# A change to a kernel

A Trainium2 kernel in Tile for eight cores. Each change is traced through the code before it is run; then its result is given, and at the end why.

## The inputs

From the reference program:

~~~python
kernel_name = 'mk_adj_ffn_d1_adj_r2_2343b5'
~~~

The reference program's inputs, by name, type and shape, before any split over the cores:

~~~text
x: bfloat16 [2048, 512]
adj: bfloat16 [2048, 2048]
L0_gnn_W: bfloat16 [8, 512, 64]
L0_gnn_a1: bfloat16 [8, 64]
L0_gnn_a2: bfloat16 [8, 64]
L0_gnn_W1: bfloat16 [256, 512]
L0_gnn_b1: bfloat16 [256]
L0_gnn_W2: bfloat16 [128, 256]
L0_gnn_b2: bfloat16 [128]
L0_gnn_W3: bfloat16 [256, 128]
L0_gnn_b3: bfloat16 [256]
L0_gnn_W4: bfloat16 [512, 256]
L0_gnn_b4: bfloat16 [512]
L0_ffn_gate_W: bfloat16 [512, 8]
L0_ffn_gate_b: bfloat16 [8]
L0_ffn_expert_W: bfloat16 [8, 512, 512]
L0_ffn_expert_b: bfloat16 [8, 512]
~~~

## The kernel

This version passes the check below. Lines that stand in the diff are not repeated here, as marked.

~~~python
import numpy as np
import ml_dtypes
from concourse import mybir
from concourse.replica_groups import get_cc_xor_peer_info
BF = mybir.dt.bfloat16
F32 = mybir.dt.float32
ALU = mybir.AluOpType
AF = mybir.ActivationFunctionType
AX = mybir.AxisListType
ENG = mybir.EngineType
GROUPS = [list(range(8))]
N, F, H, D = 2048, 512, 8, 64
R = 256
def input_shard_spec():
    rows = ("core_a", "core_b", "hbm")
    return {"x": (rows, None), "adj": (rows, None)}
def kernel(tc, ins, outs):
    nc = tc.nc
    out = outs[0]
    with tc.sbuf_pool(name="sb", bufs=1) as sb:
        body(tc, nc, ins, out, sb)
NOSYNC = mybir.DependencyClass.NoSync
# ... lines 23 to 77 stand in the diff
    nc = tc.nc
    with tc.manual_schedule(), tc.sbuf_pool(name="sb", bufs=1) as sb:
        body(tc, nc, ins, outs[0], sb)
def body(tc, nc, ins, out, sb):
    with tc.sbuf_pool(name="fr", bufs=1) as fr:
        env = front(tc, nc, ins, sb, fr)
    rest(tc, nc, out, sb, env)
def front(tc, nc, ins, sb, fr):
    V, A, P, T = nc.vector, nc.scalar, nc.gpsimd, nc.tensor
    def load(name, shape, src, eng=None, dt=BF, pool=None):
# ... lines 88 to 115 stand in the diff
    V.memset(neg1[:], -1.0)
    ones1 = sb.tile([1, 128], BF, name="ones1")
    V.memset(ones1[:], 1.0)
    ones128 = sb.tile([128, 128], BF, name="ones128")
    V.memset(ones128[:], 1.0)
    ones512 = fr.tile([128, 512], BF, name="ones512")
    V.memset(ones512[:], 1.0)
    wpad = sb.tile([128, 2, 2, 128], BF, name="wpad")
# ... lines 124 to 131 stand in the diff
    rs = sb.tile([128, 2], F32, name="l1rs")
    xcT = sb.tile([128, 4, R], BF, name="xcT")
    adjT = sb.tile([128, 16, R], BF, name="adjT")
    W1T = sb.tile([128, 4, 256], BF, name="W1T")
    W2T = sb.tile([128, 2, 128], BF, name="W2T")
    W3T = sb.tile([128, 256], BF, name="W3T")
    W4T = sb.tile([128, 2, 512], BF, name="W4T")
    whb = fr.tile([128, 2, H, D], BF, name="whb")
    dsr = sb.tile([128, 2, 2, 8], F32, name="dsr")
    dss = sb.tile([128, 2, 2, 8], F32, name="dss")
    ed = sb.tile([128, 2, 8], F32, name="ed")
    edr = sb.tile([128, 2, 8], F32, name="edr")
    g = sb.tile([128, 16], F32, name="g")
    X = [sb.tile([128, H, D + 1], BF, name=f"X{t}") for t in range(2)]
    Xa = [sb.tile([128, 8, H, D + 1], BF, name=f"Xa{t}") for t in range(2)]
    ga = sb.tile([128, 8, 16], F32, name="ga")
    wz = sb.tile([128, 512], BF, name="wz")
    gT = sb.tile([128, 16, 128], BF, name="gT")
    wb = sb.tile([128, H, R], BF, name="wb")
    xb = sb.tile([128, 2, F], F32, name="xb")
# ... lines 152 to 169 stand in the diff
        for t in range(2):
            V.bn_stats(out=st[:, t], in_=x[:, t])
            V.bn_aggr(out=mv[:, t], in_=st[:, t])
            V.tensor_scalar(out=xc[:, t], in0=x[:, t], scalar1=mv[:, t, 0:1], scalar2=None, op0=ALU.subtract)
            tposes([xcv[:, t, :, k] for k in range(4)], xcT[:, :, t * 128:(t + 1) * 128], A.copy)
        V.tensor_scalar(out=rs[:], in0=mv[:, :, 1], scalar1=1e-5, scalar2=None, op0=ALU.add)
        P.tensor_tensor(out=rs[:], in0=rs[:], in1=hf[:, 0:2], op=ALU.pow)
        for t in range(2):
            m = ps.tile([128, H, D], F32, name="pm", bufs=4)
# ... lines 179 to 193 stand in the diff
                                                remote_sem=cc.sems[0], repeat="R p f -> S p R f")
            i1 = cc.remote_dma_broadcast_einops(Xa[1][:].rearrange("p r h d -> p r (h d)"), X[1][:].rearrange("p h d -> p (h d)"),
                                                remote_sem=cc.sems[2], repeat="R p f -> S p R f")
            trig = cc.last_trigger
            cc.wait_inc(cc.sems[1], ig, acquire=[ga[:]])
            cc.wait_inc(cc.sems[0], i0, acquire=[Xa[0][:]])
            cc.wait_inc(cc.sems[2], i1, acquire=[Xa[1][:]])
        eW = sb.tile([128, 8, 4, F], BF, name="eW")
# ... lines 202 to 246 stand in the diff
            T.matmul(po[it][:, b, c0:c1], lhsT, rhs, start=((it, b) not in started), stop=last, skip_group_check=True)
            started.add((it, b))
# ... lines 249 to 257 stand in the diff
                             func=AF.Relu, bias=neg1[:])
            elif what == "ts":
                M[j] = at.tile([128, H, R], BF, name="M", bufs=4)
                for h in range(H):
                    V.tensor_scalar(out=M[j][:, h], in0=wb[:, h], scalar1=ga[:, r, t * 8 + h:t * 8 + h + 1], scalar2=1.0,
                                    op0=ALU.mult, op1=ALU.max)
            elif what == "mask":
                PP[j] = at.tile([128, H, R], BF, name="P", bufs=5)
                (P if eng == "p" else V).tensor_tensor(out=PP[j][:], in0=M[j][:], in1=adjT[:, j].unsqueeze(1).broadcast_to([128, H, R]), op=ALU.mult)
            elif what == "E":
                for it in range(2):
                    for b in range(2):
                        acc(it, b, adjT[:, j, it * 128:(it + 1) * 128], Xa[t][:, r, 4 * b:4 * b + 4], 0, 260, False)
            elif what == "main":
                for it in range(2):
                    for h in range(H):
                        b = h // 4
# ... lines 275 to 293 stand in the diff
    h2 = sb.tile([128, R], BF, name="h2")
    h3 = sb.tile([128, 2, R], BF, name="h3")
    x1 = sb.tile([128, 2, F], F32, name="x1")
    xm = sb.tile([128, 2, F], BF, name="xm")
    xmv = xm[:].rearrange("p t (f k) -> p t f k", k=4)
    xmT = sb.tile([128, 4, R], BF, name="xmT")
    st2 = sb.tile([128, 2, 6], F32, name="l2st")
    mv2 = sb.tile([128, 2, 2], F32, name="l2mv")
    rs2 = sb.tile([128, 2], F32, name="l2rs")
    cb = sb.tile([128, 2, 8], F32, name="cb")
    cT = sb.tile([8, 2, 128], BF, name="cT")
# ... lines 305 to 324 stand in the diff
                T.matmul(pm[:, 0:128], W2T[:, k], h1[:, k, TS[t]], start=(k == 0), stop=(k == 1))
            A.activation(out=h2[:, TS[t]], in_=pm[:, 0:128], func=AF.Relu, bias=bcol[:, 2:3])
        def s_3(t):
# ... lines 328 to 450 stand in the diff
~~~

## The check

Each version is built for the chip and then run in the instruction-level simulator with its race detector on. The run must end, and the outputs must be finite and agree with the reference within bounds. A version can fail by a data race, a semaphore race, a deadlock, NaN or inf, wrong values, a read of memory that it has not written, or a refusal by the build. The simulator fills memory that was never written with NaN and refuses most reads of bytes that still belong to an earlier tile. Tile gives a tile its slot at its first write; tiles of one tag take their slots in the order in which the code first writes them, while other ready work may be reordered; a deadlock over slots is found when the kernel is built.

## Change 1, to the kernel above

~~~diff
--- before.py
+++ after.py
@@ -23,55 +23,42 @@
 SYNC = mybir.DependencyClass.Sync
 def after(tc, inst, dep, why):
     tc.add_manual_dep(inst.ins, dep.ins.name, mybir.DependencyInfo(SYNC, mybir.DependencyReason.DATA), reason=why)
-def plan(order):
-    ev = []
-    act = dve = pool = 0.6
-    queue = list(order)
-    z_free = 0.0
-    masks = []
-    done = {}
-    kind = {}
-    total = 22.0
+def plan(order, nb, npool):
+    ev, done, masks = [], {}, []
+    act, dve, pool = 0.0, 0.8, 1.5
+    queue, b, p = list(order), 0, 0
     while queue or masks:
-        if queue and act <= dve + 0.2 and len(masks) < 3:
+        due = sorted(m for m in masks if m[0] <= max(dve, act))
+        if due or not queue:
+            t, j = sorted(masks)[0]
+            masks.remove((t, j))
+            if p < npool and pool <= max(dve, t) + 1.0:
+                p += 1
+                st = max(pool, t + 0.1)
+                pool = st + 4.05
+                done[j] = pool
+                ev.append((st, "mask", j, "p"))
+            else:
+                st = max(dve, t + 0.1)
+                dve = st + 1.2
+                done[j] = dve
+                ev.append((st, "mask", j, "v"))
+        elif b < nb and act <= dve:
             j = queue.pop(0)
-            kind[j] = "B"
-            zt = max(z_free, act - 0.5)
-            ev.append((zt, "z", j, None))
-            st = max(act, zt + 0.6)
-            act = st + 1.85
-            z_free = act
-            ev.append((st, "relu", j, None))
-            ev.append((zt + 0.1, "E", j, None))
+            b += 1
+            ev.append((act, "z", j, None))
+            ev.append((act + 0.01, "E", j, None))
+            ev.append((act + 0.6, "relu", j, None))
+            act += 2.45
             masks.append((act, j))
-            continue
-        ready = [m for m in masks if m[0] <= max(dve, pool)] or (masks if not queue else [])
-        if ready and pool <= dve and pool + 4.2 < total and ready[0][0] <= pool + 1.0:
-            t, j = ready[0]
-            masks.remove(ready[0])
-            st = max(pool, t + 0.1)
-            pool = st + 4.1
-            ev.append((st, "mask", j, "p"))
-            done[j] = pool
-            continue
-        ready = [m for m in masks if m[0] <= dve] or (masks if not queue else [])
-        if ready:
-            t, j = ready[0]
-            masks.remove(ready[0])
-            st = max(dve, t + 0.1)
-            dve = st + 1.2
-            ev.append((st, "mask", j, "v"))
-            done[j] = dve
-            continue
-        if queue:
+        else:
             j = queue.pop(0)
-            kind[j] = "C"
             ev.append((dve, "ts", j, None))
             ev.append((dve + 1.6, "mask", j, "v"))
             dve += 2.8
             done[j] = dve
     for j, t in done.items():
-        ev.append((t + 0.15, "main", j, None))
+        ev.append((t + 0.2, "main", j, None))
     ev.sort(key=lambda e: e[0])
     return ev
 def kernel(tc, ins, outs):
@@ -88,28 +75,31 @@
         t = (pool or sb).tile(shape, dt, name=name)
         (eng or nc.sync).dma_start(out=t[:], in_=src)
         return t
-    x = load("x", [128, 2, F], ins["x"].rearrange("(t p) f -> p t f", p=128))
+    x = sb.tile([128, 2, F], BF, name="x")
+    nc.sync.dma_start(out=x[:, 0], in_=ins["x"][0:128])
+    nc.scalar.dma_start(out=x[:, 1], in_=ins["x"][128:256])
     W = load("W", [128, H, 4, D], ins["L0_gnn_W"].rearrange("h (p k) d -> p h k d", p=128), A, pool=fr)
     ident_d = nc.inline_tensor(np.eye(128).astype(ml_dtypes.bfloat16), name="ident_c")
     ident = load("ident", [128, 128], ident_d[:])
     a2 = load("a2", [128, H, D], ins["L0_gnn_a2"][:, :].unsqueeze(0).broadcast_to([128, H, D]), pool=fr)
     a1 = load("a1", [128, H, D], ins["L0_gnn_a1"][:, :].unsqueeze(0).broadcast_to([128, H, D]), pool=fr)
     adj = load("adj", [128, 2, N], ins["adj"].rearrange("(t p) j -> p t j", p=128), pool=fr)
-    W1 = load("W1", [128, 2, 512], ins["L0_gnn_W1"].rearrange("(t p) f -> p t f", p=128), pool=fr)
-    W2 = load("W2", [128, 256], ins["L0_gnn_W2"][:, :], pool=fr)
-    W3 = load("W3", [128, 2, 128], ins["L0_gnn_W3"].rearrange("(t p) f -> p t f", p=128), pool=fr)
-    W4 = load("W4", [128, 4, 256], ins["L0_gnn_W4"].rearrange("(t p) f -> p t f", p=128), pool=fr)
+    W1 = load("W1", [128, 2, 512], ins["L0_gnn_W1"].rearrange("(t p) f -> p t f", p=128))
+    W2 = load("W2", [128, 256], ins["L0_gnn_W2"][:, :])
+    W3 = load("W3", [128, 2, 128], ins["L0_gnn_W3"].rearrange("(t p) f -> p t f", p=128))
+    W4 = load("W4", [128, 4, 256], ins["L0_gnn_W4"].rearrange("(t p) f -> p t f", p=128))
     b4 = load("b4", [128, F], ins["L0_gnn_b4"][:].unsqueeze(0).broadcast_to([128, F]))
     bcol = sb.tile([128, 5], BF, name="bcol")
     nc.sync.dma_start(out=bcol[:, 0:2], in_=ins["L0_gnn_b1"].rearrange("(t p) -> p t", p=128))
     nc.sync.dma_start(out=bcol[:, 2:3], in_=ins["L0_gnn_b2"].rearrange("(t p) -> p t", p=128))
     nc.sync.dma_start(out=bcol[:, 3:5], in_=ins["L0_gnn_b3"].rearrange("(t p) -> p t", p=128))
+    bcf = sb.tile([128, 5], F32, name="bcf")
     gW = load("gW", [128, 4, 8], ins["L0_ffn_gate_W"].rearrange("(p k) e -> p k e", p=128))
     gb = load("gb", [1, 8], ins["L0_ffn_gate_b"][:].unsqueeze(0))
     eb = load("eb", [8, F], ins["L0_ffn_expert_b"][:, :])
     tri_d = nc.inline_tensor(np.broadcast_to(np.tril(np.ones((8, 8)), -1), (128, 8, 8)).astype(np.float32).copy(), name="tri_c")
     tri = load("tri", [128, 8, 8], tri_d[:], dt=F32)
-    fin = [sb.tile([128, 8, F], BF, name=f"fin{t}") for t in range(2)]
+    fin = [sb.tile([128, 8, n], BF, name=f"fin{n}_{i}") for i, n in enumerate((F, F // 2, F // 2))]
     hf = sb.tile([128, 2], F32, name="hf")
     V.memset(hf[:], -0.5)
     neg1 = sb.tile([128, 1], F32, name="neg1")
@@ -124,8 +114,8 @@
     V.memset(wpad[:], 0.0)
     gpad = fr.tile([128, 16, 128], BF, name="gpad")
     V.memset(gpad[:], 0.0)
-    V.memset(fin[0][:], 0.0)
     P.memset(fin[1][:], 0.0)
+    P.memset(fin[2][:], 0.0)
     xc = sb.tile([128, 2, F], BF, name="xc")
     st = sb.tile([128, 2, 6], F32, name="l1st")
     mv = sb.tile([128, 2, 2], F32, name="l1mv")
@@ -152,18 +142,21 @@
     xcv = xc[:].rearrange("p t (f k) -> p t f k", k=4)
     with tc.psum_pool(name="ps", bufs=1) as ps:
         def tposes(jobs, dst, copy):
-            pt = ps.tile([128, len(jobs) * 128], BF, name="pt", bufs=4)
+            pt = ps.tile([128, 1024], BF, name="pt", bufs=4)[:, 0:len(jobs) * 128]
             for q, src in enumerate(jobs):
                 T.transpose(pt[:, q * 128:(q + 1) * 128], src, ident[:])
-            copy(out=dst, in_=pt[:])
-        def group(gg, copy):
-            tposes([msk[:, it, (4 * gg + q) * 128:(4 * gg + q + 1) * 128] for q in range(4) for it in range(2)],
-                   adjT[:, 4 * gg:4 * gg + 4], copy)
-        def proj(t, s, a):
-            pr = fr.tile([128, H, D], BF, name="prod", bufs=2)
-            V.tensor_tensor(out=pr[:], in0=whb[:, t], in1=a[:], op=ALU.mult)
-            V.tensor_reduce(out=dsr[:, t, s], in_=pr[:], axis=AX.X, op=ALU.add)
-            V.tensor_scalar(out=dss[:, t, s], in0=dsr[:, t, s], scalar1=rs[:, t:t + 1], scalar2=None, op0=ALU.mult)
+            copy(out=dst, in_=pt)
+        order = [2 * r + t for t in range(2) for r in range(8)]
+        def group(gg):
+            pt = ps.tile([128, 4, R], BF, name="pt", bufs=4)
+            for q in range(4):
+                j = order[4 * gg + q]
+                for it in range(2):
+                    T.transpose(pt[:, q, it * 128:(it + 1) * 128], adj[:, it, j * 128:(j + 1) * 128], ident[:])
+            return pt
+        def group_out(gg, pt):
+            j = order[4 * gg]
+            V.tensor_scalar(out=adjT[:, j:j + 7:2], in0=pt[:], scalar1=0.0, scalar2=None, op0=ALU.is_gt)
         warm = ps.tile([128, 512], F32, name="pm", bufs=4)
         for _ in range(11):
             T.matmul(warm[:], ones128[:], ones512[:], start=True, stop=True)
@@ -179,15 +172,35 @@
             for k in range(4):
                 T.matmul(m[:], xcT[:, k, t * 128:(t + 1) * 128], W[:, :, k], start=(k == 0), stop=(k == 3))
             A.copy(out=whb[:, t], in_=m[:])
-        proj(0, 0, a2)
-        A.activation(out=ed[:, 0], in_=dss[:, 0, 0], func=AF.Exp)
-        proj(1, 0, a2)
-        A.activation(out=ed[:, 1], in_=dss[:, 1, 0], func=AF.Exp)
+        adjp = [group(gg) for gg in range(4)]
+        prod = fr.tile([128, 2, 2, H, D], BF, name="prod")
+        for t in range(2):
+            P.tensor_tensor(out=prod[:, t, 1], in0=whb[:, t], in1=a1[:], op=ALU.mult)
+        P.memset(fin[0][:], 0.0)
+        for t in range(2):
+            V.tensor_tensor(out=prod[:, t, 0], in0=whb[:, t], in1=a2[:], op=ALU.mult)
+            V.tensor_reduce(out=dsr[:, t, 0], in_=prod[:, t, 0], axis=AX.X, op=ALU.add)
+        for t in range(2):
+            V.tensor_scalar(out=dss[:, t, 0], in0=dsr[:, t, 0], scalar1=rs[:, t:t + 1], scalar2=None, op0=ALU.mult)
+        for t in range(2):
+            V.tensor_reduce(out=dsr[:, t, 1], in_=prod[:, t, 1], axis=AX.X, op=ALU.add)
+        for t in range(2):
+            V.tensor_scalar(out=dss[:, t, 1], in0=dsr[:, t, 1], scalar1=rs[:, t:t + 1], scalar2=None, op0=ALU.mult)
         A.activation(out=g[:].rearrange("p (t h) -> p t h", t=2), in_=dss[:, :, 0], func=AF.Exp, scale=-0.8)
+        A.activation(out=ed[:], in_=dss[:, :, 0], func=AF.Exp)
+        wv = wpad[:].rearrange("p t u (q c) -> p t u q c", c=32)
+        for u in range(2):
+            A.activation(out=wv[:, :, u, :, u], in_=dss[:, :, 1, u:8:2], func=AF.Exp, scale=-0.8)
+        pt = ps.tile([128, 512], BF, name="pm", bufs=4)
+        for q, (u, t) in enumerate([(0, 0), (0, 1), (1, 0), (1, 1)]):
+            T.transpose(pt[:, q * 128:(q + 1) * 128], wpad[:, t, u], ident[:])
+        A.copy(out=wz[:], in_=pt[:])
         for t in range(2):
             V.tensor_scalar(out=edr[:, t], in0=ed[:, t], scalar1=rs[:, t:t + 1], scalar2=None, op0=ALU.mult)
             V.tensor_copy(out=X[t][:, :, D], in_=ed[:, t])
             V.tensor_tensor(out=X[t][:, :, 0:D], in0=whb[:, t], in1=edr[:, t].unsqueeze(2).broadcast_to([128, H, D]), op=ALU.mult)
+            if t == 0:
+                group_out(0, adjp[0])
         with tc.collective(replica_groups=GROUPS, shared_outs=[Xa[0][:], ga[:], Xa[1][:]], sems=3) as cc:
             ig = cc.remote_dma_broadcast_einops(ga[:], g[:], remote_sem=cc.sems[1], repeat="R p f -> S p R f")
             i0 = cc.remote_dma_broadcast_einops(Xa[0][:].rearrange("p r h d -> p r (h d)"), X[0][:].rearrange("p h d -> p (h d)"),
@@ -202,45 +215,35 @@
         for e in range(8):
             d = nc.sync.dma_start(out=eW[:, e], in_=ins["L0_ffn_expert_W"][e].rearrange("(p k) f -> p k f", p=128))
             after(tc, d, trig, "exchange first")
-        msk = fr.tile([128, 2, N], BF, name="msk")
-        for t in range(2):
-            V.tensor_scalar(out=msk[:, t], in0=adj[:, t], scalar1=0.0, scalar2=None, op0=ALU.is_gt)
-        for t in range(2):
-            proj(t, 1, a1)
-        group(0, A.copy)
-        group(1, A.copy)
-        wv = wpad[:].rearrange("p t u (q c) -> p t u q c", c=32)
-        for u in range(2):
-            A.activation(out=wv[:, :, u, :, u], in_=dss[:, :, 1, u:8:2], func=AF.Exp, scale=-0.8)
-        tposes([wpad[:, t, u] for u in range(2) for t in range(2)], wz[:], V.tensor_copy)
-        V.tensor_copy(out=gpad[:].rearrange("p j (q c) -> p j q c", c=32)[:, :, :, 0:2],
-                      in_=ga[:].rearrange("p r (t q c) -> p (r t) q c", t=2, q=4))
-        for gg in range(2):
-            tposes([gpad[:, 8 * gg + q] for q in range(8)], gT[:, 8 * gg:8 * gg + 8], V.tensor_copy)
         pw = [ps.tile([128, 512], F32, name="pm", bufs=4) for q in range(4)]
         for q in range(4):
             T.matmul(pw[q][:], ones128[32 * q:32 * q + 2], wz[32 * q:32 * q + 2], start=True, stop=True)
-        for q in range(4):
+        P.tensor_copy(out=gpad[:].rearrange("p (t r) (q c) -> p t r q c", t=2, c=32)[:, 0, :, :, 0:2],
+                      in_=ga[:].rearrange("p r (t q c) -> p t r q c", t=2, q=4)[:, 0])
+        P.tensor_copy(out=gpad[:].rearrange("p (t r) (q c) -> p t r q c", t=2, c=32)[:, 1, :, :, 0:2],
+                      in_=ga[:].rearrange("p r (t q c) -> p t r q c", t=2, q=4)[:, 1])
+        tposes([gpad[:, q] for q in range(8)], gT[:, 0:8], A.copy)
+        for q in range(2):
             A.copy(out=wb[:, 2 * q:2 * q + 2], in_=pw[q][:])
-        group(2, V.tensor_copy)
-        group(3, V.tensor_copy)
-        tposes([W1[:, m, k * 128:(k + 1) * 128] for k in range(4) for m in range(2)], W1T[:], V.tensor_copy)
-        tposes([W2[:, k * 128:(k + 1) * 128] for k in range(2)], W2T[:], A.copy)
-        tposes([W3[:, m] for m in range(2)], W3T[:], A.copy)
-        tposes([W4[:, m, k * 128:(k + 1) * 128] for k in range(2) for m in range(4)], W4T[:], V.tensor_copy)
+        group_out(1, adjp[1])
+        for q in range(2, 4):
+            V.tensor_copy(out=wb[:, 2 * q:2 * q + 2], in_=pw[q][:])
+        group_out(2, adjp[2])
+        group_out(3, adjp[3])
+        tposes([gpad[:, 8 + q] for q in range(8)], gT[:, 8:16], V.tensor_copy)
+        P.tensor_copy(out=bcf[:], in_=bcol[:])
         for t in range(2):
             P.tensor_tensor(out=xb[:, t], in0=x[:, t], in1=b4[:], op=ALU.add)
     return dict(locals())
 def rest(tc, nc, out, sb, env):
     V, A, P, T = nc.vector, nc.scalar, nc.gpsimd, nc.tensor
-    (fin, hf, neg1, ones1, ident, adjT, W1T, W2T, W3T, W4T, Xa, ga, wz, gT, wb, xb, bcol, gW, gb, eb, tri, eW) = (env[k] for k in (
-        "fin hf neg1 ones1 ident adjT W1T W2T W3T W4T Xa ga wz gT wb xb bcol gW gb eb tri eW").split())
+    (fin, hf, neg1, ones1, order, ident, adjT, W1, W2, W3, W4, W1T, W2T, W3T, W4T, Xa, ga, wz, gT, wb, xb, bcol, bcf, gW, gb, eb, tri, eW) = (env[k] for k in (
+        "fin hf neg1 ones1 order ident adjT W1 W2 W3 W4 W1T W2T W3T W4T Xa ga wz gT wb xb bcol bcf gW gb eb tri eW").split())
     enc = sb.tile([128, 2, H, D], BF, name="enc")
     with tc.psum_pool(name="psa", bufs=1) as ps, tc.sbuf_pool(name="at", bufs=1) as at:
-        po = [ps.tile([128, 2, 512], F32, name=f"po{it}") for it in range(2)]
-        order = [2 * r + t for t in range(2) for r in range(8)]
-        ev = plan(order)
+        ev = plan(order, 10, 5)
         M, PP, Z = {}, {}, {}
+        po = []
         started = set()
         left = {(it, b): sum(1 for e in ev if e[1] == "main") for it in range(2) for b in range(2)}
         def acc(it, b, lhsT, rhs, c0, c1, last):
@@ -249,9 +252,12 @@
         for _, what, j, eng in ev:
             r, t = j // 2, j % 2
             if what == "z":
+                first = not Z
                 Z[j] = ps.tile([128, 4, 512], F32, name="z")
                 for q in range(4):
-                    T.matmul(Z[j][:, q], gT[32 * q:32 * q + 2, j], wz[32 * q:32 * q + 2], start=True, stop=True)
+                    T.matmul(Z[j][:, q], gT[32 * q:32 * q + 2, t * 8 + r], wz[32 * q:32 * q + 2], start=True, stop=True)
+                if first:
+                    po += [ps.tile([128, 2, 512], F32, name=f"po{it}") for it in range(2)]
             elif what == "relu":
                 M[j] = at.tile([128, H, R], BF, name="M", bufs=4)
                 A.activation(out=M[j][:].rearrange("p h i -> p (h i)"), in_=Z[j][:].rearrange("p q i -> p (q i)"),
@@ -275,19 +281,21 @@
                         if h % 4 == 0:
                             left[it, b] -= 1
                         acc(it, b, PP[j][:, h, it * 128:(it + 1) * 128], Xa[t][:, r, h], (h % 4) * 65, (h % 4) * 65 + 65, left[it, b] == 0)
+        HN = []
         for it in range(2):
             pov = po[it][:, :, 0:260].rearrange("p b (h d) -> p b h d", d=65)
             rc = at.tile([128, 2, 4], F32, name="rc", bufs=2)
             V.reciprocal(out=rc[:], in_=pov[:, :, :, 64])
-            hn = at.tile([128, 2, 4, D], F32, name="hn", bufs=2)
-            hr = at.tile([128, 2, 4, D], F32, name="hr", bufs=2)
-            hm = at.tile([128, 2, 4, D], F32, name="hm", bufs=2)
+            hn = at.tile([128, 2, 4, D], BF, name="hn", bufs=2)
+            hm = at.tile([128, 2, 4, D], BF, name="hm", bufs=2)
             for b in range(2):
                 V.tensor_tensor(out=hn[:, b], in0=pov[:, b, :, 0:64], in1=rc[:, b].unsqueeze(2).broadcast_to([128, 4, D]), op=ALU.mult)
             A.activation(out=hm[:], in_=hn[:], func=AF.Exp)
-            V.tensor_scalar(out=hr[:], in0=hn[:], scalar1=0.0, scalar2=-1.0, op0=ALU.max, op1=ALU.add)
-            V.scalar_tensor_tensor(out=enc[:, it].rearrange("p h d -> p (h d)"), in0=hm[:].rearrange("p b h d -> p (b h d)"), scalar=1.0,
-                                   in1=hr[:].rearrange("p b h d -> p (b h d)"), op0=ALU.min, op1=ALU.add)
+            HN.append((hn, hm))
+        for it in range(2):
+            hn, hm = HN[it]
+            V.tensor_scalar(out=hm[:], in0=hm[:], scalar1=1.0, scalar2=-1.0, op0=ALU.min, op1=ALU.add)
+            V.tensor_tensor(out=enc[:, it].rearrange("p (b h) d -> p b h d", b=2), in0=hm[:], in1=hn[:], op=ALU.max)
     encT = sb.tile([128, 4, R], BF, name="encT")
     ev = enc[:].rearrange("p t h d -> p t (h d)")
     h1 = sb.tile([128, 2, R], BF, name="h1")
@@ -305,20 +313,29 @@
     fo = sb.tile([128, 2, F], BF, name="fo")
     TS = [slice(0, 128), slice(128, 256)]
     with tc.psum_pool(name="ps2", bufs=1) as ps:
+        wmt = ps.tile([128, 512], F32, name="wm")
+        def keep_warm(n):
+            for _ in range(n):
+                T.matmul(wmt[:], ident[:], eW[:, 0, 0], start=True, stop=True)
         pbig = lambda: ps.tile([128, F], F32, name="pm", bufs=4)
-        ptile = lambda: ps.tile([128, 4, 128], BF, name="pt", bufs=2)
+        ptile = lambda: ps.tile([128, 8, 128], BF, name="pt", bufs=2)[:, 0:4]
+        def wtr(jobs, dst):
+            pt = ps.tile([128, 8 * 128], BF, name="pt", bufs=2)
+            for q, src in enumerate(jobs):
+                T.transpose(pt[:, q * 128:(q + 1) * 128], src, ident[:])
+            A.copy(out=dst, in_=pt[:, 0:128 * len(jobs)])
         def s_tr(t):
             pt = ptile()
             for k in range(4):
                 T.transpose(pt[:, k], ev[:, t, k * 128:(k + 1) * 128], ident[:])
-            V.tensor_copy(out=encT[:, :, TS[t]], in_=pt[:])
+            V.tensor_copy(out=encT[:, :, TS[t]], in_=pt)
         def s_1(t):
             pm = pbig()
             for m in range(2):
                 for k in range(4):
                     T.matmul(pm[:, TS[m]], W1T[:, k, m * 128:(m + 1) * 128], encT[:, k, TS[t]], start=(k == 0), stop=(k == 3))
-            for m in range(2):
-                A.activation(out=h1[:, m, TS[t]], in_=pm[:, TS[m]], func=AF.Relu, bias=bcol[:, m:m + 1])
+            A.activation(out=h1[:, 0, TS[t]], in_=pm[:, TS[0]], func=AF.Relu, bias=bcol[:, 0:1])
+            V.tensor_scalar(out=h1[:, 1, TS[t]], in0=pm[:, TS[1]], scalar1=bcf[:, 1:2], scalar2=0.0, op0=ALU.add, op1=ALU.max)
         def s_2(t):
             pm = pbig()
             for k in range(2):
@@ -328,123 +345,166 @@
             pm = pbig()
             for m in range(2):
                 T.matmul(pm[:, TS[m]], W3T[:, m * 128:(m + 1) * 128], h2[:, TS[t]], start=True, stop=True)
-            for m in range(2):
-                A.activation(out=h3[:, m, TS[t]], in_=pm[:, TS[m]], func=AF.Relu, bias=bcol[:, 3 + m:4 + m])
+            A.activation(out=h3[:, 0, TS[t]], in_=pm[:, TS[0]], func=AF.Relu, bias=bcol[:, 3:4])
+            V.tensor_scalar(out=h3[:, 1, TS[t]], in0=pm[:, TS[1]], scalar1=bcf[:, 4:5], scalar2=0.0, op0=ALU.add, op1=ALU.max)
         def s_4(t):
             pm = pbig()
             for k in range(2):
                 T.matmul(pm[:], h3[:, k, TS[t]], W4T[:, k], start=(k == 0), stop=(k == 1))
             V.tensor_tensor(out=x1[:, t], in0=pm[:], in1=xb[:, t], op=ALU.add)
+        def s_bn(t):
             V.bn_stats(out=st2[:, t], in_=x1[:, t])
+        def s_rs(t):
             V.bn_aggr(out=mv2[:, t], in_=st2[:, t])
             V.tensor_scalar(out=rs2[:, t:t + 1], in0=mv2[:, t, 1:2], scalar1=1e-5, scalar2=None, op0=ALU.add)
             P.tensor_tensor(out=rs2[:, t:t + 1], in0=rs2[:, t:t + 1], in1=hf[:, 0:1], op=ALU.pow)
-        def s_5(t):
+        def s_xm(t):
             V.tensor_scalar(out=xm[:, t], in0=x1[:, t], scalar1=mv2[:, t, 0:1], scalar2=rs2[:, t:t + 1],
                             op0=ALU.subtract, op1=ALU.mult)
+        def s_xt(t):
             pt = ptile()
             for k in range(4):
                 T.transpose(pt[:, k], xmv[:, t, :, k], ident[:])
-            A.copy(out=xmT[:, :, TS[t]], in_=pt[:])
+            A.copy(out=xmT[:, :, TS[t]], in_=pt)
         PG = {}
         def s_g(t):
-            PG[t] = ps.tile([128, 8], F32, name="pg", bufs=2)
+            PG[t] = ps.tile([128, 8], F32, name="pg")
             T.matmul(PG[t][:], ones1[:], gb[:], start=True, stop=False)
             for k in range(4):
                 T.matmul(PG[t][:], xmT[:, k, TS[t]], gW[:, k], start=False, stop=(k == 3))
         def small(name, shape):
             return sb.tile(shape, F32, name=name, bufs=2)
+        CBB = {}
         def s_g2(t):
             sc = small("sc", [128, 8])
             V.tensor_scalar(out=sc[:], in0=PG[t][:], scalar1=1e-4, scalar2=None, op0=ALU.max)
+            yield
             mx = small("mx", [128, 1])
             V.tensor_reduce(out=mx[:], in_=sc[:], axis=AX.X, op=ALU.max)
+            yield
             sh = small("sh", [128, 8])
             sm = small("sm", [128, 1])
             V.tensor_scalar(out=sh[:], in0=sc[:], scalar1=mx[:], scalar2=None, op0=ALU.subtract)
+            yield
             A.activation(out=sh[:], in_=sh[:], func=AF.Exp, accum_out=sm[:])
             gt = small("gt", [128, 8, 8])
             ge = small("ge", [128, 8, 8])
             other = sc[:].unsqueeze(1).broadcast_to([128, 8, 8])
             me = sc[:].unsqueeze(2).broadcast_to([128, 8, 8])
             V.tensor_tensor(out=ge[:], in0=other, in1=me, op=ALU.is_ge)
+            yield
             V.tensor_tensor(out=gt[:], in0=other, in1=me, op=ALU.is_gt)
+            yield
             V.tensor_tensor(out=ge[:], in0=ge[:], in1=tri[:], op=ALU.mult)
+            yield
             V.tensor_tensor(out=gt[:], in0=gt[:], in1=ge[:], op=ALU.max)
+            yield
             rk = small("rk", [128, 8])
             V.tensor_reduce(out=rk[:], in_=gt[:], axis=AX.X, op=ALU.add)
+            yield
             V.reciprocal(out=sm[:], in_=sm[:])
+            yield
             pr = small("pr", [128, 8])
             V.tensor_scalar(out=pr[:], in0=sh[:], scalar1=sm[:], scalar2=0.1, op0=ALU.mult, op1=ALU.max)
+            yield
             tt = small("tt", [128, 1])
             cu = small("cu", [128, 8])
             V.scalar_tensor_tensor(out=cu[:], in0=rk[:], scalar=1.5, in1=pr[:], op0=ALU.is_lt, op1=ALU.mult)
+            yield
             V.tensor_reduce(out=tt[:], in_=cu[:], axis=AX.X, op=ALU.add)
+            yield
             V.reciprocal(out=tt[:], in_=tt[:])
+            yield
             V.tensor_scalar(out=cb[:, t], in0=cu[:], scalar1=tt[:], scalar2=0.5, op0=ALU.mult, op1=ALU.mult)
+            yield
             cbb = sb.tile([128, 8], BF, name="cbb", bufs=2)
             V.tensor_copy(out=cbb[:], in_=cb[:, t])
-            return cbb
-        def s_g3(t, cbb):
-            pc = ps.tile([8, 128], BF, name="pg", bufs=2)
-            T.transpose(pc[:], cbb[:], ident[:])
+            yield
+            CBB[t] = cbb
+        def s_g3(t):
+            pc = ps.tile([8, 128], BF, name="pg")
+            T.transpose(pc[:], CBB[t][:], ident[:])
             V.tensor_copy(out=cT[:, t], in_=pc[:])
         ACC = {}
-        def expert_mm(t, e):
-            pm = pbig()
+        def expert_mm(t, e, cs=slice(0, F)):
+            pm = pbig()[:, 0:cs.stop - cs.start]
             for k in range(4):
-                T.matmul(pm[:], xmT[:, k, TS[t]], eW[:, e, k], start=(k == 0), stop=(k == 3))
+                T.matmul(pm, xmT[:, k, TS[t]], eW[:, e, k, cs], start=(k == 0), stop=(k == 3))
             return pm
-        def expert_acc(t, e, pm, last):
-            nx = None if last else sb.tile([128, F], F32, name=f"acc{t}", bufs=2)
-            dst = fo[:, t] if last else nx[:]
-            V.scalar_tensor_tensor(out=dst, in0=pm[:], scalar=cb[:, t, e:e + 1], in1=ACC[t][:], op0=ALU.mult, op1=ALU.add)
-            ACC[t] = nx
-        def bias_mm(t):
-            pm = pbig()
-            T.matmul(pm[:], cT[:, t], eb[:], start=True, stop=True)
-            ACC[t] = sb.tile([128, F], F32, name=f"acc{t}", bufs=2)
-            V.tensor_tensor(out=ACC[t][:], in0=pm[:], in1=x1[:, t], op=ALU.add)
-        def send(cc, t):
+        def expert_acc(t, e, pm, cs=slice(0, F)):
+            n = cs.stop - cs.start
+            if e == 7:
+                dst = fo[:, t, cs]
+            else:
+                nx = sb.tile([128, F], F32, name="acc", bufs=3)[:, 0:n]
+                dst = nx
+            V.scalar_tensor_tensor(out=dst, in0=pm, scalar=cb[:, t, e:e + 1], in1=ACC[t, cs.start], op0=ALU.mult, op1=ALU.add)
+            ACC[t, cs.start] = dst
+        def bias_mm(t, cs=slice(0, F)):
+            pm = pbig()[:, 0:cs.stop - cs.start]
+            T.matmul(pm, cT[:, t], eb[:, cs], start=True, stop=True)
+            ACC[t, cs.start] = sb.tile([128, F], F32, name="acc", bufs=3)[:, 0:cs.stop - cs.start]
+            V.tensor_tensor(out=ACC[t, cs.start], in0=pm, in1=x1[:, t, cs], op=ALU.add)
+        def send(cc, i, t, cs, dst):
             for arm in tc.SwitchCoreId([ENG.Pool], n=128):
                 r = arm.logical % 8
                 if r != 0:
                     pi = get_cc_xor_peer_info(arm.logical, r)
-                    cc.remote_dma(fin[t][:, r], fo[:, t], remote_sem=cc.sems[t],
+                    cc.remote_dma(dst[:, r], fo[:, t, cs], remote_sem=cc.sems[i],
                                   pid=pi.peer_pid, routing_id=pi.peer_routing_id, dma_engine_mask=pi.peer_dma_mask)
                 else:
-                    if t == 0:
-                        cc.wait_entry_barrier(synchronizes=[fin[0][:], fin[1][:]])
+                    if i == 0:
+                        cc.wait_entry_barrier(synchronizes=[f[:] for f in fin])
                     tot = sum(bin(get_cc_xor_peer_info(arm.logical + q, q).peer_dma_mask).count("1") for q in range(1, 8))
-                    cc.wait_inc(cc.sems[t], tot, acquire=[fin[t][:]])
+                    cc.wait_inc(cc.sems[i], tot, acquire=[dst[:]])
             ov = out.rearrange("(r t p) f -> p t r f", p=128, t=2)
-            nc.sync.dma_start(out=ov[:, t, 0], in_=fo[:, t])
-            nc.sync.dma_start(out=ov[:, t, 1:8], in_=fin[t][:, 1:8])
+            nc.sync.dma_start(out=ov[:, t, 0, cs], in_=fo[:, t, cs])
+            nc.sync.dma_start(out=ov[:, t, 1:8, cs], in_=dst[:, 1:8])
+        wtr([W1[:, m, k * 128:(k + 1) * 128] for k in range(4) for m in range(2)], W1T[:])
+        wtr([W2[:, k * 128:(k + 1) * 128] for k in range(2)], W2T[:])
+        wtr([W3[:, m] for m in range(2)], W3T[:])
+        wtr([W4[:, m, k * 128:(k + 1) * 128] for k in range(2) for m in range(4)], W4T[:])
+        keep_warm(4)
         for f in (s_tr, s_1, s_2, s_3):
             for t in range(2):
                 f(t)
+                keep_warm(1)
         s_4(0)
+        s_bn(0)
+        keep_warm(3)
         s_4(1)
-        s_5(0)
+        keep_warm(8)
+        s_rs(0)
+        s_bn(1)
+        s_xm(0)
+        s_xt(0)
+        s_rs(1)
         s_g(0)
         p0 = [expert_mm(0, 0)]
-        s_5(1)
-        cbb = s_g2(0)
+        s_xm(1)
+        g0 = s_g2(0)
+        for _ in g0:
+            pass
         p0 += [expert_mm(0, 1)]
+        s_xt(1)
         s_g(1)
         p0 += [expert_mm(0, 2)]
-        s_g3(0, cbb)
+        s_g3(0)
         bias_mm(0)
-        cbb = s_g2(1)
+        g1 = s_g2(1)
         for e in range(8):
-            expert_acc(0, e, p0[e], e == 7)
+            expert_acc(0, e, p0[e])
             if e + 3 < 8:
                 p0.append(expert_mm(0, e + 3))
-            if e == 3:
-                s_g3(1, cbb)
-        with tc.collective(replica_groups=GROUPS, shared_outs=[fin[0][:], fin[1][:]], sems=2) as cc:
-            send(cc, 0)
-            bias_mm(1)
-            for e in range(8):
-                expert_acc(1, e, expert_mm(1, e), e == 7)
-            send(cc, 1)
+            for _ in range(4):
+                next(g1, None)
+            if e == 6:
+                s_g3(1)
+        halves = [slice(0, 256), slice(256, 512)]
+        with tc.collective(replica_groups=GROUPS, shared_outs=[f[:] for f in fin], sems=3) as cc:
+            send(cc, 0, 0, slice(0, F), fin[0])
+            for c, cs in enumerate(halves):
+                bias_mm(1, cs)
+                for e in range(8):
+                    expert_acc(1, e, expert_mm(1, e, cs), cs)
+                send(cc, 1 + c, 1, cs, fin[1 + c])
~~~

### Trace

1. Inventory, in diff order.
- `plan(order, nb, npool)` is rewritten and called with `10, 5`.
- Loads: `x` is split over two queues, W1 to W4 move from `fr` to `sb`, `bcf` is new, and `fin` becomes three tiles (512, 256 and 256 wide).
- Front: tag `pt` is fixed at 1024 bf16, adjacency transposes go raw into `pt` with the `is_gt` in `group_out`, `prod` is one tile, `wz` is staged through tag `pm`, and `gpad` is filled by GpSimd in (t r) order.
- Attention: `po` is created after the first `z`, and `z` reads `gT[..., t * 8 + r]`. ELU becomes a max form.
- Tail: tag `wm`, `keep_warm`, `wtr`, split `s_bn/s_rs/s_xm/s_xt`, `pg` from `bufs=2` to the pool's 1, `s_g2` as a generator, tag `acc` with 3 buffers, and one full and two half sends on three semaphores.

2. Plan by hand.
- First trips: chunk 0 is B (relu 0.6, Pool mask 2.55, done 6.6). Chunk 1 is C (ts 0.8, mask 2.4, done 3.6). Chunk 2 is B (relu 3.05, Vector mask 5.0, done 6.2).
- Middle: 6 is B (relu 10.4, Pool mask 12.35), 7 is C (ts 11.1), 8 is B (relu 12.85).
- Last: 14 is the tenth B (relu 22.65, mask 24.6) and 15 is C (ts 25.8, mask 27.4).
- Can M's four slots or P's five wedge? At most about two M tiles await a mask. The oldest P, chunk 0, is consumed at 6.8, when only 1, 0 and 2 have been written. Slots recycle in emitted order.

3. Accumulation. The first event is `z` for chunk 0 at 0.0, then `E` at 0.01, so `po` exists by then. That `E` writes columns 0..260 of each (it, b) bank with `start=True`, and every later matmul omits it. By the Trainium skill's PSUM page a start clears the bits of its whole bank; here each bank gets one start, over all the columns used later. `z` takes four banks and `po` 2 + 2, eight in all.

4. Indices. `order` is 0, 2, ..., 14, 1, 3, ..., 15. Group 0 writes `adjT[:, 0:7:2]` (0, 2, 4, 6), group 1 8:15:2, group 2 1:8:2 and group 3 9:16:2, matching four transposed blocks each. `gpad` slot t*8+r is what `z` reads. The ELU is max(min(exp(h),1)-1, h): exp(h)-1 for negative h, h otherwise.

5. Front slots. Among printed lines, `pt` sees two `xcT` uses, four `adjp` tiles, then two `gpad` uses. The first `gpad` use needs `adjp[0]` freed, and `group_out(0, adjp[0])` is written before the exchange. For the second the slot of `adjp[1]` serves, read by `group_out(1, adjp[1])`, written before the second `tposes`. `pm`: the four `pw` tiles follow `warm`, two `m` and the `wz` staging, all read earlier. Lines 152 to 169 are partly left out. GpSimd's new operands (`prod`, `gpad`, `bcf` among them) are all SBUF.

6. Tail banks: `wm` 1, `pm` 4, `pt` 2 (8*128*2 = 2048 bytes each) and `pg` 1, eight in total. So `pg` now has one slot, because `PG[t] = ps.tile([128, 8], F32, name="pg")` carries no `bufs` and the pool has `bufs=1`.

7. Does every `pg` tile have its last reader written before the next tile's first write? The order is:
- `s_g(0)` writes `PG[0]`; `for _ in g0: pass` runs all of `s_g2(0)`, whose `sc` instruction reads it. The slot frees.
- `s_g(1)` writes `PG[1]`.
- `s_g3(0)` makes `pc` under name `pg` and transposes into it. The slot still belongs to `PG[1]`.
- `bias_mm(0)` uses `cT[:, 0]`, copied from that `pc`.
- `g1 = s_g2(1)` only creates a generator. The read `V.tensor_scalar(out=sc[:], in0=PG[t][:], ...)` for t = 1 is issued at the first `next(g1, None)`, after `expert_acc(0, 0, ...)`.
Thus `pc` needs a slot whose release depends on a read written later.

8. Could the Vector engine do that read early anyway? The kernel opens `tc.manual_schedule()`, so the written order stands. On Vector the order is `V.tensor_copy(out=cT[:, t], in_=pc[:])`, `bias_mm(0)`'s add, `expert_acc(0, 0)`, then the `sc` read of `PG[1]`. The skill's PSUM page calls VectorE's queue strict FIFO. The copy waits for the transpose into `pc`, the transpose waits for release of `PG[1]`, and that release waits for `sc`, behind the copy on the same queue. The cycle closes. The earlier version ran the same tile order with two `pg` slots: there `pc` took `PG[0]`'s slot, whose reader was already issued.

9. Remaining places.
- `pm`: `p0[0..2]` and the bias tile fill four slots; `p0[3]` follows `expert_acc(0, 0)`. No inversion.
- Generator: fifteen yields; sixteen `next` calls are reached at e = 3, so `CBB[1]` exists before `s_g3(1)` at e = 6.
- `acc`: each step reads the previous tile and writes the next, with three slots. It recycles.
- Sends: `fin[1]` and `fin[2]` are 256 wide, matching the slices; the entry barrier at i = 0 names all three; `cc.sems[0..2]` are separate. The memsets of `fin` precede the `synchronizes` list.
- `bcf` is written from `bcol` before `s_1` and `s_3` read columns 1 and 4.

10. Weighing. The one fault found is the `pg` inversion: one slot, with `PG[1]` live across `s_g3(0)`. In written order it holds on every run and does not depend on timing. Only a scheduler that lifts the `sc` read ahead of the `cT` copy would escape it, and the manual schedule speaks against that. The forecast is a slot deadlock, probably found at build time.

Verdict before the run: it deadlocks (chance of passing: 10 in 100).

### Result

The version deadlocked.

~~~text
concourse.bass_interp.DeadlockException: Deadlock detected!
Tile pg_1041 (needed by I-1042, InstMatmult from kernel.py::426) is waiting for a slot of tag 'pg' (without tag= or offset=, a tile's tag is its name) of pool 'ps2' (bufs=1); all of that tag's slots are held by pg_1030.
If the tiles on a line above must be live at the same time, raise bufs= for their tag or give some of them another tag.
Core 0, ins I-1043, InstTensorCopy from kernel.py::427 deadlocked waiting for instruction I-1042, InstMatmult from kernel.py::426 to complete in instruction I-1043
Core 0, ins I-1045, InstMatmult from kernel.py::445 deadlocked waiting for instruction I-1043, InstTensorCopy from kernel.py::427 to complete in instruction I-1045
Core 0, ins I-1045, InstMatmult from kernel.py::445 deadlocked waiting for instruction I-1042, InstMatmult from kernel.py::426 to start in instruction I-1045
Core 0, ins I-1047, InstTensorTensor from kernel.py::447 deadlocked waiting for instruction I-1045, InstMatmult from kernel.py::445 to complete in instruction I-1047
Core 0, ins I-1047, InstTensorTensor from kernel.py::447 deadlocked waiting for instruction I-1043, InstTensorCopy from kernel.py::427 to start in instruction I-1047
Core 0, ins I-1049, InstTensorScalarPtr from kernel.py::441 deadlocked waiting for instruction I-1047, InstTensorTensor from kernel.py::447 to complete in instruction I-1049
Core 0, ins I-1051, InstMatmult from kernel.py::432 deadlocked waiting for instruction I-1045, InstMatmult from kernel.py::445 to start in instruction I-1051
Core 0, ins I-1052, InstMatmult from kernel.py::432 deadlocked waiting for instruction I-1051, InstMatmult from kernel.py::432 to start in instruction I-1052
Core 0, ins I-1052, InstMatmult from kernel.py::432 deadlocked waiting for instruction I-1045, InstMatmult from kernel.py::445 to start in instruction I-1052
Core 0, ins I-1053, InstMatmult from kernel.py::432 deadlocked waiting for instructi
~~~

## Trying a fix

Steps 7 and 8 found this fault. `pg_1041` is `pc` of `s_g3(0)`, first written by I-1042 (line 426); `pg_1030` is `PG[1]`, holding the only slot. I-1043 is the `cT` copy. The message is cut before the `sc` read. With eight banks used, reordering serves better than another slot.

~~~diff
--- before.py
+++ after.py
@@ -488,7 +488,7 @@
         p0 += [expert_mm(0, 1)]
         s_xt(1)
-        s_g(1)
         p0 += [expert_mm(0, 2)]
         s_g3(0)
+        s_g(1)
         bias_mm(0)
         g1 = s_g2(1)
~~~

Tag `pg` now serves `PG[0]`, `pc` of t = 0, `PG[1]`, `pc` of t = 1, and each reader is written before the next tile's first write. `s_g(1)` waits only for the first `cT` copy, and the first `next(g1, None)` still follows it. The eight banks and the four `pm` slots are unchanged. A race or wrong value in the large rest of the change may have been hidden, which is the main remaining risk. Chance of passing: 82 in 100.

The patched version passed the check.

The run confirms that with `s_g(1)` written after `s_g3(0)` one `pg` slot suffices, and no second fault showed; the patched version was not run on a chip. The patch cures the fault for the check. It gives up starting the second gate's matmuls before the first gate's transpose. The forecast's "`s_g(1)` waits only for the first `cT` copy" is false: four of its five matmuls also read the `xmT` that `s_xt(1)` writes.

## Why change 1 failed

A tile gives up its slot only after its last access, so with one slot each tile's last reader must be able to run before the next tile's first write; that is how Tile releases tiles. Before the change `bufs=2` protected these lines: `pc` took the slot of `PG[0]`, whose reader was already written, while `PG[1]` kept the other.

On a chip. The build stops while the instructions are being ordered, so no program exists and nothing reaches a chip.

The trace in hindsight. Steps 6 to 8 decided it: one `pg` slot, `PG[1]` live across `s_g3(0)`, and its reader behind the copy to `cT`. The patched version keeps the one slot and passes; the version before the change had the same order with two slots and passed, so the fault was that order together with one slot. Two steps, 2 and 5, are false in details. Step 2, whose chunk numbers are places in `order`, says "The oldest P, chunk 0": chunk 1's mask is at 2.4, before chunk 0's at 2.55, so chunk 1's P is oldest, consumed at 3.8. Its finding on the P slots is unaffected. Step 5 says that lines 152 to 169 are partly left out, but the diff prints them all; and it counts `warm` among the tiles read earlier, but `warm` is never read, and its slot frees after its last matmul. Its finding on the front slots is unaffected. The fifteen yields, eight banks and sixteen `next` calls hold. Step 8's "the written order stands" was an assumption about the builder, supported by the result. Step 10's doubt about when the deadlock is found is settled: at the build.

To carry over. When a change cuts a tag's `bufs` to n, list each tile's first write and last read in the order the code issues them; a generator's instructions are issued where it is advanced. At each first write, fewer than n earlier tiles of the tag may have a last access that cannot run before it; where all n slots are held by such tiles, the build deadlocks, and more slots, another tag for one of the tiles or another order of the code can cure it.
